# A change to a kernel

A Trainium2 kernel in raw Bass for eight cores. Each change is traced through the code before it is run; then its result is given, and at the end why.

## The inputs

From the reference program:

~~~python
kernel_name = 'mk_seq_postln_d1_jaxref_2048_bd54ba'
def setup_inputs(seed: int = 0):
    np.random.seed(seed)
    _w = jnp.asarray
    def _L0_attn_setup():
        import jax, jax.numpy as jnp
        import numpy as np
        B, T, D = (4, 2048, 2048)
        HS, NH, NG = (128, 16, 4)
        R = NH // NG
        key = jax.random.key(seed)
        ks = jax.random.split(key, 8)
        s = 0.02
        return {'x': jax.random.normal(ks[0], (B, T, D), dtype=jnp.float32), 'WQ': jax.random.normal(ks[1], (HS * NH, D), dtype=jnp.float32) * s, 'bQ': jax.random.normal(ks[2], (HS * NH,), dtype=jnp.float32) * s, 'WK': jax.random.normal(ks[3], (HS * NG, D), dtype=jnp.float32) * s, 'bK': jax.random.normal(ks[4], (HS * NG,), dtype=jnp.float32) * s, 'WV': jax.random.normal(ks[5], (HS * NG, D), dtype=jnp.float32) * s, 'bV': jax.random.normal(ks[6], (HS * NG,), dtype=jnp.float32) * s, 'proj': jax.random.normal(ks[7], (HS * NH, D), dtype=jnp.float32) * s}
    _L0_attn_in = _L0_attn_setup()
    def _L0_ffn_setup():
        import jax, jax.numpy as jnp
        import numpy as np
        HIDDEN = 2048
        INTER = 5632
        B, S = (2, 2048)
        def _ternary(key, shape):
            return jax.random.randint(key, shape, -1, 2).astype(jnp.float32)
        key = jax.random.key(seed)
        ks = jax.random.split(key, 7)
        x = jax.random.normal(ks[0], (B, S, HIDDEN), dtype=jnp.float32)
        gate_w = _ternary(ks[1], (INTER, HIDDEN))
        up_w = _ternary(ks[2], (INTER, HIDDEN))
        down_w = _ternary(ks[3], (HIDDEN, INTER))
        gate_s = jax.random.uniform(ks[4], (INTER,), minval=0.01, maxval=0.1, dtype=jnp.float32)
        up_s = jax.random.uniform(ks[5], (INTER,), minval=0.01, maxval=0.1, dtype=jnp.float32)
        down_s = jax.random.uniform(ks[6], (HIDDEN,), minval=0.01, maxval=0.1, dtype=jnp.float32)
        return {'x': x, 'gate_w': gate_w, 'up_w': up_w, 'down_w': down_w, 'gate_s': gate_s, 'up_s': up_s, 'down_s': down_s}
    _L0_ffn_in = _L0_ffn_setup()
    _d = {
        "L0_attn_x": _L0_attn_in["x"],
        "L0_attn_WQ": _L0_attn_in["WQ"],
        "L0_attn_bQ": _L0_attn_in["bQ"],
        "L0_attn_WK": _L0_attn_in["WK"],
        "L0_attn_bK": _L0_attn_in["bK"],
        "L0_attn_WV": _L0_attn_in["WV"],
        "L0_attn_bV": _L0_attn_in["bV"],
        "L0_attn_proj": _L0_attn_in["proj"],
        "L0_ffn_gate_w": _L0_ffn_in["gate_w"],
        "L0_ffn_up_w": _L0_ffn_in["up_w"],
        "L0_ffn_down_w": _L0_ffn_in["down_w"],
        "L0_ffn_gate_s": _L0_ffn_in["gate_s"],
        "L0_ffn_up_s": _L0_ffn_in["up_s"],
        "L0_ffn_down_s": _L0_ffn_in["down_s"],
    }
    _x0 = _d["L0_attn_x"]
    _d["L0_attn_x"] = jax.random.normal(jax.random.fold_in(jax.random.key(seed), 1), (2, 4096, 2048), dtype=_x0.dtype)
    del _x0
    return _d
~~~

## The kernel

This version passes the check below. Parts that the changes do not touch are left out, as marked.

~~~python
import math
import numpy as np
import ml_dtypes
import concourse.bass as bass
import concourse.mybir as mybir
from concourse.bass_utils import run_bass_kernel_spmd
F32 = mybir.dt.float32
BF16 = mybir.dt.bfloat16
AF = mybir.ActivationFunctionType
OP = mybir.AluOpType
AX = mybir.AxisListType
D = 2048
CT = 16
DQ = 512
T = 4096
NQ = 1024
NT = 8
IT = 44
HI = 6
# ... lines 20 to 24 left out
class Prog:
# ... lines 26 to 36 left out
    def op(self, eng, fn, waits=(), inc=True):
        name = self.sem(self.own[eng]) if inc else None
        self.q[eng].append((fn, [w for w in waits if w is not None], name, 1))
# ... lines 40 to 43 left out
    def pe(self, fn, waits=(), inc=False):
        return self.op("tensor", fn, waits, inc)
    def ve(self, fn, waits=(), inc=True):
        return self.op("vector", fn, waits, inc)
    def se(self, fn, waits=(), inc=True):
        return self.op("scalar", fn, waits, inc)
    def dma(self, eng, fn, sem, waits=()):
        name = self.sem(sem)
        self.q[eng].append((fn, [w for w in waits if w is not None], name, 16))
        self.cnt[name] += 16
        return (name, self.cnt[name])
    def wait(self, eng, waits):
        self.q[eng].append((None, [w for w in waits if w is not None], None, 0))
    def emit(self):
        with self.nc.Block() as blk:
            for eng, items in self.q.items():
                def body(e, items=items):
                    seen = {}
                    for fn, waits, name, k in items:
                        for s, v in waits:
# ... lines 64 to 73 left out
def build_program():
# ... lines 75 to 77 left out
    xT = din("xT", [NT, 128, CT, 512])
# ... lines 79 to 81 left out
    wvd = din("wvd", [128, CT, DQ])
# ... lines 83 to 90 left out
    gsd = din("gsd", [128, IT])
    usd = din("usd", [128, IT])
    dsd = din("dsd", [1, D])
    mskd = din("mskd", [128, 512], BF16)
    idbd = din("idbd", [128, 128], BF16)
    outd = nc.dram_tensor("outd", [NQ, D], F32, kind="ExternalOutput").ap()
    x1fd = nc.dram_tensor("x1fd", [NQ, D], F32, kind="Internal").ap()
    out_r = outd.rearrange("(q p) o -> q p o", p=128)
    x1f_r = x1fd.rearrange("(q p) o -> q p o", p=128)
    x1f_c = x1fd.rearrange("(q p) o -> p q o", p=128)
    def sb(name, shape, dt, kb):
        return nc.alloc_sbuf_tensor_at(name, [128] + shape, dt, offset=BASE + int(kb * KB))
    kT = [sb("kT%d" % j, [4, 512], BF16, 80 + 8 * j) for j in range(HI)]
    vv = [sb("vv%d" % j, [4, 512], BF16, kb) for j, kb in enumerate((84, 92, 100, 108, 116, 124, 16, 20))]
    wkn = sb("wkn", [4, D], BF16, 0)
    qw = sb("qw", [CT, 256], BF16, 24)
    wk = sb("wk", [CT, DQ], BF16, 0)
    wv = sb("wv", [CT, DQ], BF16, 64)
# ... lines 109 to 115 stand in the diff
    qn = sb("qn", [DQ], BF16, 205)
    LSC = sb("lsc", [4, 512], F32, 24)
    LPP = [sb("lpp0", [4, 512], BF16, 184), sb("lpp1", [3, 512], BF16, 188)]
    LZN = sb("lzn", [512], BF16, 191)
    USC = sb("usc_", [8, 512], F32, 152)
    UPP = sb("upp", [8, 512], BF16, 184)
    UZN = sb("uzn", [512], BF16, 78)
    x1b = sb("x1b", [D], BF16, 74)
    y1 = [sb("y1%d" % i, [D], F32, kb) for i, kb in enumerate((168, 176, 152, 160))]
    pt = [sb("pt%d" % i, [4, 128], BF16, 192 + i) for i in range(4)]
    zT = [sb("zT%d" % i, [4, 128], BF16, 196 + i) for i in range(4)]
    x1T = [sb("x1T0", [CT, 512], BF16, 0), sb("x1T1", [CT, 512], BF16, 16)]
    gu = [sb("gu%d" % i, [2, CT, 128], BF16, 32 + 8 * i) for i in range(4)]
    hT = [sb("hT0", [IT, 512], BF16, 64), sb("hT1", [IT, 512], BF16, 108)]
    dT = [sb("dT%d" % i, [4, 512], BF16, 152 + 4 * i) for i in range(8)]
    sil = [sb("sil%d" % i, [512], F32, 200 + 2 * i) for i in range(2)]
    y2 = sb("y2", [NT, D], F32, 0)
    x1r = sb("x1r", [NT, 512], F32, 184)
    dsb = [sb("dsb0", [512], F32, 200), sb("dsb1", [512], F32, 202)]
    bvb = sb("bvb", [DQ], F32, 200)
    bqb = sb("bqb", [DQ], F32, 202)
    msk = sb("msk", [512], BF16, 204)
    o = 206.0
    def small(name, shape, dt=F32, size=4):
        nonlocal o
        t = sb(name, shape, dt, o)
        o += -(-math.prod(shape) * size // 32) * 32 / KB
        return t
    gsc = small("gsc", [IT])
    usc = small("usc", [IT])
    bkc = small("bkc", [4])
    bkh = small("bkh", [4, 2], BF16, 2)
# ... lines 148 to 151 left out
    mx = small("mx", [2, 8])
    nmx = small("nmx", [NT])
    sm = small("sm", [NT, 2])
    rec = small("rec", [NT])
    st = small("st", [2, 4, 6])
    mv = small("mv", [2, 2])
# ... lines 158 to 164 stand in the diff
    bank = [nc.alloc_psum_tensor("pb%d" % i, [128, 512], F32) for i in range(8)]
    bankb = [b[:].bitcast(BF16) for b in bank]
    P = Prog(nc)
    bf = [None] * 8
    t_wk, t_wv = [None] * CT, [None] * CT
    t_x = [[None] * CT for _ in range(NT)]
    def load_piece(dst, src, lo, hi, sem, table, waits=()):
        tk = P.dma("gpsimd", lambda e: e.dma_start(out=dst[:, lo:hi, :], in_=src[:, lo:hi, :]),
                   sem, waits)
        for ct in range(lo, hi):
# ... lines 175 to 188 stand in the diff
    const("bkc", bkc[:], bkd)
    const("bvb", bvb[:], bvr.broadcast_to([128, DQ]), [t_x[0][4]])
    const("bqr", stg[0][:], bqr.unsqueeze(0).broadcast_to([128, 4, DQ]), [t_x[1][15]])
    for nm, dst, src in (("bq16", bq16[:], bqd), ("idb", idb[:], idbd), ("msk", msk[:], mskd),
                         ("gsc", gsc[:], gsd), ("usc", usc[:], usd)):
        const(nm, dst, src)
# ... lines 195 to 198 left out
    def stage(src, table, i, dst, b, gate=None):
        tl = P.dma("sync", lambda e: e.dma_start(out=stg[b][:], in_=src), "stg%d" % b,
                   [t_stg[b], gate])
        fold_q.append((b, tl, table, i, dst))
    def fold():
        b, tl, table, i, dst = fold_q.pop(0)
        t1 = P.ve(lambda e: e.tensor_add(stg[b][:, 0:2, :], stg[b][:, 0:2, :], stg[b][:, 2:4, :]),
                  [tl])
        t_stg[b] = table[i] = P.ve(
# ... lines 208 to 210 left out
    def stage_wq(b, gate=None):
        nonlocal n_wq
        i = n_wq
        n_wq += 1
        stage(wqd[i], t_wq, i, wqs[:, i, :], b, gate)
# ... lines 216 to 222 left out
        for _ in range(n):
# ... lines 224 to 228 left out
    def folds_pj(n):
        for _ in range(n):
            b = fold()
            if n_pj < 16 and b < 2:
                stage_pj(b)
    t_kT = [[None] * 4 for _ in range(NT)]
    t_vv = [None] * 32
    t_own = [None] * 6
    t_qT = [None] * NT
    t_kv = [None] * NT
    def evac_k(j, dq, bk, tm):
        t_kT[j][dq] = bf[bk] = P.se(lambda e: e.activation(
            out=kT[j][:, dq, :], in_=bank[bk][:], func=AF.Identity,
            bias=bkc[:, dq:dq + 1]), [tm, t_c["bkc"]])
    def evac_v(j, sv, bk, tm):
        t_vv[j * 4 + sv] = bf[bk] = P.ve(lambda e: e.tensor_add(
# ... lines 245 to 255 stand in the diff
            tm = mm_k(j, dq, ct, bk, [t_x[j][ct], bf[bk] if ct == 0 else None], ct == CT - 1)
        evac_k(j, dq, bk, tm)
    def v_group(j, sv, bk):
        for ct in range(CT):
# ... lines 260 to 290 stand in the diff
                tm = P.pe(lambda e, ct=ct, dq=dq: e.matmul(
                    bank[dq][:], wqs[:, ct, dq * 128:(dq + 1) * 128], xown[:, ct, :],
                    start=(ct == 0), stop=(ct == CT - 1)),
                    [t_wq[ct], t_own[3], bf[dq]] if ct == 0 else [t_wq[ct]], ct == CT - 1)
                if ct == CT - 1:
                    t_qT[0] = bf[dq] = P.se(lambda e, dq=dq: e.activation(
                        out=qT[:, dq, 0:512], in_=bank[dq][:], func=AF.Identity,
                        bias=bqc[:, dq:dq + 1]), [tm, t_bqc])
        for i in range(1, 4):
            t_qT[i] = t_qT[0]
    t_qn = [None] * NT
# ... lines 302 to 308 stand in the diff
                start=(ct == 0), stop=(ct == CT - 1)),
                [bf[bk], t_wq[CT - 1], t_own[5]] if ct == 0 else (), ct == CT - 1)
        if i > 5:
            t_kv[i] = tm
        t_qn[i] = bf[bk] = P.ve(lambda e: e.tensor_add(qn[:], bank[bk][:], bqb[:]),
                                [tm, t_bqb, t_qn_free])
    def q_turn(i, bk):
        nonlocal t_qn_free
        for dq in range(4):
            tm = P.pe(lambda e, dq=dq: e.transpose(
                bankb[bk][:, dq * 128:(dq + 1) * 128], qn[:, dq * 128:(dq + 1) * 128],
                idb[:]), [bf[bk], t_qn[i], t_c["idb"]] if dq == 0 else (), dq == 3)
        t_qn_free = tm
# ... lines 322 to 343 stand in the diff
            t_bqc = P.ve(lambda e: e.tensor_reduce(bqc[:], bq16[:], axis=AX.X, op=OP.add),
                         [t_c["bq16"]])
            t_bqb = t_stg[0] = P.ve(
                lambda e: e.tensor_add(bqb[:], stg[0][:, 0, :], stg[0][:, 1, :]), [t])
            stage_wq(0)
        if j < 5:
            folds_wq([0, 3, 4, 4, 5][j])
        if j == 5:
            load_x(6, [t_kv[4], t_own[4], t_wq[14]])
            load_x(7, [t_kv[5], t_own[5]])
            t_wkn = [P.dma("gpsimd", lambda e, h=h: e.dma_start(
# ... lines 355 to 359 left out
    place = {i: m for m, i in enumerate(order)}
# ... lines 361 to 364 left out
    t_zn_free = None
    t_pt = [None] * 4
    t_zT = [None] * 4
    t_zTr = [None] * NT
    t_exp = [None] * NT
# ... lines 370 to 380 stand in the diff
                    bank[6][:, 2 * (i - HI):2 * (i - HI) + 2], qT[:, g, i * 128:(i + 1) * 128],
                    bkh[:, g, :], start=(g == 0), stop=(g == 3)),
                    [bf[6], t_bkh, t_qT[6], t_qT[7]] if i == 6 and g == 0 else (), i == 7 and g == 3)
        t_qb = bf[6] = P.ve(lambda e: e.tensor_reduce(
            qb[:], bank[6][:, 0:4].rearrange("p (i h) -> p i h", i=2), axis=AX.X, op=OP.add), [tm])
        for h in range(8):
            bk = (0, 1, 7)[h % 3]
            for d in (2 * h, 2 * h + 1):
                for g in range(4):
                    tm = P.pe(lambda e, d=d, g=g, bk=bk: e.matmul(
                        bank[bk][:, (d % 2) * 256:(d % 2 + 1) * 256],
                        wkn[:, g, d * 128:(d + 1) * 128], qT[:, g, HI * 128:NQ],
                        start=(g == 0), stop=(g == 3)),
                        [bf[bk], *t_wkn, t_qT[6], t_qT[7]] if d % 2 == 0 and g == 0 else (),
                        d % 2 == 1 and g == 3)
            dst = qw[:, 2 * h:2 * h + 2, :].rearrange("p d t -> p (d t)")
            if h % 2 == 0:
                t_a = bf[bk] = P.se(lambda e, dst=dst, bk=bk: e.activation(
                    out=dst, in_=bank[bk][:], func=AF.Copy), [tm, t_sc["l"]])
            else:
                t_b = bf[bk] = P.ve(lambda e, dst=dst, bk=bk: e.tensor_copy(dst, bank[bk][:]),
                                    [tm, t_sc["l"]])
        t_qw = t_a
        t_qw2.append(t_b)
    t_z = [None] * NT
    t_zn = [None] * NT
    t_x1b = [None] * NT
    t_xb_free = None
    t_st1 = [None] * NT
# ... lines 410 to 415 stand in the diff
    def sc_of(i):
        return (USC, "u") if i > 3 else (LSC, "l")
    def pp_of(i):
        return (UPP, "u") if i > 3 else (LPP[(3 - i) % 2], (3 - i) % 2)
    buf1 = [0, 1, 0, 1, 0, 1, 2, 3]
    def load_xq(m):
        i, b = order[m], buf1[m]
        w = [t_st1[order[m - 2]], t_x1b[order[m - 2]]] if 2 <= m < 6 else ([t_stg[b]] if m < 2 else [t_exp[4][-1]])
        t_xq[i] = P.dma("sync", lambda e: e.dma_start(out=y1[b][:], in_=xq[i]), "xq%d" % b,
                        [t for t in w if t is not None])
    def scores(i):
# ... lines 427 to 433 stand in the diff
                for dq in range(4):
                    tm = P.pe(lambda e, c=c, dq=dq, bk=bk: e.matmul(
                        bank[bk][:], qT[:, dq, i * 128:(i + 1) * 128], kT[c][:, dq, :],
                        start=(dq == 0), stop=(dq == 3 and c < i)),
                        [bf[bk], t_qT[i], t_kT[c][3]] if dq == 0 else (), dq == 3 and c < i)
# ... lines 439 to 445 stand in the diff
                tm = P.pe(lambda e, bk=bk: e.matmul(
                    bank[bk][:], idb[:], msk[:], start=False, stop=True), [t_c["msk"], t_c["idb"]], True)
            tv = bf[bk] = P.ve(lambda e, c=c, bk=bk: e.tensor_scalar(
                out=buf[:, i - c, :], in0=bank[bk][:],
                scalar1=qb[:, i - HI:i - HI + 1] if c >= HI else 0.0, scalar2=None,
                op0=OP.add, op1=OP.max, accum_out=mx[:, b, c:c + 1]),
                [tm, t_sc.get(key), t_qb if c >= HI else None])
        tn = P.ve(lambda e: e.tensor_reduce(
            nmx[:, i:i + 1], mx[:, b, 0:i + 1], axis=AX.X, op=OP.max, negate=True), [tv])
        t_nm[i] = tn
        t_last_sc[i] = tm
    def softmax(i):
        buf, key = sc_of(i)
        pb, pkey = pp_of(i)
        tn = t_nm[i]
        n = i + 1
        cuts = [(0, (n + 1) // 2, 0), ((n + 1) // 2, n, 1)] if n > 2 else [(0, n, 0)]
        te = []
        for lo, hi, h in cuts:
            te.append(P.se(lambda e, lo=lo, hi=hi, h=h: e.activation(
                out=pb[:, lo:hi, :], in_=buf[:, lo:hi, :], func=AF.Exp,
                bias=nmx[:, i:i + 1], scale=1.0, accum_out=sm[:, i, h:h + 1]), [tn, t_pp.get(pkey)]))
        t_sc[key] = te[-1]
        t_exp[i] = [te[0] if p < cuts[0][1] else te[-1] for p in range(n)]
    def turn_p(i, c):
        nonlocal nt, npt
        pb, pkey = pp_of(i)
        bk = T_BANKS[nt % len(T_BANKS)]
        nt += 1
        r = npt % 4
        npt += 1
        for j in range(4):
            tm = P.pe(lambda e, j=j: e.transpose(
                bankb[bk][:, j * 128:(j + 1) * 128], pb[:, i - c, j * 128:(j + 1) * 128], idb[:]),
                [bf[bk], t_exp[i][i - c]] if j == 0 else (), j == 3)
        t_pp[pkey] = tm
        tv = bf[bk] = P.se(lambda e: e.activation(
# ... lines 483 to 494 stand in the diff
                r, tv = ready[m - 2]
                for j in range(4):
                    first, last = m == 2 and j == 0, m == len(cs) + 1 and j == 3
                    tm = P.pe(lambda e, c=c, r=r, j=j, first=first, last=last: e.matmul(
                        bank[Z_BANK][:], pt[r][:, j, :], vv[c][:, j, :],
                        start=first, stop=last),
                        [tv, t_vv[c * 4 + 3], bf[Z_BANK] if first else None] if j == 0 else (), j == 3)
                t_pt[r] = tm
            if m in hooks:
                hooks[m]()
        t_z[i] = tm
        zn = UZN if i > 3 else LZN
        t_zn[i] = bf[Z_BANK] = P.ve(lambda e: e.tensor_copy(zn[:], bank[Z_BANK][:]),
                                    [tm, t_zn_free])
# ... lines 509 to 511 left out
        bk = T_BANKS[nt % len(T_BANKS)]
# ... lines 513 to 520 left out
    def reciprocal(i):
        if i > 1:
            t1 = P.ve(lambda e: e.tensor_scalar(
                out=rec[:, i:i + 1], in0=sm[:, i, 0:1], scalar1=sm[:, i, 1:2], scalar2=RSQ,
                op0=OP.add, op1=OP.mult), [t_exp[i][-1]])
        else:
            t1 = P.ve(lambda e: e.tensor_scalar(
                out=rec[:, i:i + 1], in0=sm[:, i, 0:1], scalar1=RSQ, scalar2=None,
                op0=OP.mult), [t_exp[i][-1]])
        t_rec[i] = P.ve(lambda e: e.reciprocal(rec[:, i:i + 1], rec[:, i:i + 1]), [t1])
    def project(i, c, pb):
        b, h = buf1[place[i]], place[i] % 2
        if c == 0:
            reciprocal(i)
        for d in range(4):
            tm = P.pe(lambda e, d=d: e.matmul(
                bank[pb][:], zT[i % 4][:, d, :], pjs[:, d, c * 512:(c + 1) * 512],
                start=(d == 0), stop=(d == 3)),
                [bf[pb], t_zTr[i], t_pj[4 * c + 3]] if d == 0 else (), d == 3)
        ty = bf[pb] = P.ve(lambda e: e.scalar_tensor_tensor(
# ... lines 541 to 550 stand in the diff
                out=ve_[:, h:h + 1], in0=mv[:, h, 1:2], scalar1=float(EPS), scalar2=None, op0=OP.add),
                [t1])
    def norm_a(i):
        b, h = buf1[place[i]], place[i] % 2
        t1 = P.se(lambda e: e.activation(out=lnv[:, h:h + 1], in_=ve_[:, h:h + 1], func=AF.Ln), [t_stat[i]])
        t1 = P.se(lambda e: e.activation(out=rstd[:, h:h + 1], in_=lnv[:, h:h + 1], func=AF.Exp,
                                         scale=-0.5), [t1])
        t_n[i] = P.ve(lambda e: e.tensor_scalar(
            out=y1[b][:], in0=y1[b][:], scalar1=mv[:, h, 0:1], scalar2=rstd[:, h:h + 1],
            op0=OP.subtract, op1=OP.mult), [t1])
        t_st1[i] = P.dma("sync", lambda e: e.dma_start(out=x1f_r[i], in_=y1[b][:]), "x1f%d" % b, [t_n[i]])
    def norm_b(i):
        m, b = place[i], buf1[place[i]]
        t_x1b[i] = P.se(lambda e: e.activation(out=x1b[:], in_=y1[b][:], func=AF.Copy),
                        [t_n[i], t_xb_free])
        if m + 2 < 6:
            load_xq(m + 2)
    def turn_x1(i):
        nonlocal nt, t_xb_free
        for h in range(2):
            bk = T_BANKS[nt % len(T_BANKS)]
            nt += 1
            for d in range(8):
                tm = P.pe(lambda e, d=d, h=h, bk=bk: e.transpose(
                    bankb[bk][:, d * 128:(d + 1) * 128],
                    x1b[:, (h * 8 + d) * 128:(h * 8 + d + 1) * 128], idb[:]),
                    [bf[bk], t_x1b[i]] if d == 0 else (), d == 7)
            src = bankb[bk].rearrange("p (d t) -> p d t", d=8)
            dst = x1T[i // 4][:, h * 8:h * 8 + 8, (i % 4) * 128:(i % 4 + 1) * 128]
            if h == 0:
                ta = bf[bk] = P.se(lambda e, dst=dst, src=src: e.activation(
                    out=dst, in_=src, func=AF.Copy), [tm])
            else:
                tb = bf[bk] = P.ve(lambda e, dst=dst, src=src: e.tensor_copy(dst, src), [tm])
        t_xb_free = tm
        t_x1T[i] = [ta, tb]
# ... lines 587 to 591 left out
    t_h = [[None, None] for _ in range(IT)]
    nu = 0
    def load_gu(it, waits=()):
        nonlocal ngu
        s = ngu % 4
        ngu += 1
        gu_at[it] = (s, P.dma("gpsimd", lambda e: e.dma_start(out=gu[s][:], in_=gud[it]),
                              "gu%d" % s, list(waits) + [t_gu_free[s]]))
    def half(it, tch, w, bk, more=()):
        s, tg = gu_at[it]
        xw = [t for i in range(4 * tch, 4 * tch + 4) for t in t_x1T[i]]
        for ct in range(CT):
            tm = P.pe(lambda e, ct=ct: e.matmul(
                bank[bk][:], gu[s][:, w, ct, :], x1T[tch][:, ct, :],
                start=(ct == 0), stop=(ct == CT - 1)),
                [tg, bf[bk]] + xw if ct == 0 else (), ct == CT - 1)
        t_gu_free[s] = tm
        return tm
    def unit(it, tch, gb, ub, more=(), between=()):
        nonlocal nu
        s = nu % 2
        nu += 1
        tm = half(it, tch, 0, gb)
        ta = bf[gb] = P.se(lambda e: e.activation(
            out=sil[s][:], in_=bank[gb][:], func=AF.Silu, scale=gsc[:, it:it + 1]),
            [tm, t_sil[s], t_c["gsc"], *more])
        for fn in between:
            fn()
        tm = half(it, tch, 1, ub)
        t_h[it][tch] = bf[ub] = t_sil[s] = P.ve(lambda e: e.scalar_tensor_tensor(
            out=hT[tch][:, it, :], in0=bank[ub][:], scalar=usc[:, it:it + 1],
# ... lines 623 to 634 stand in the diff
    scores(2)
    softmax(2)
    folds_pj(1)
    q_turn(4, 5)
# ... lines 639 to 644 stand in the diff
    scores(1)
    softmax(1)
    folds_pj(1)
# ... lines 648 to 653 stand in the diff
    values(1)
    q_tile(7, 1)
    folds_pj(1)
    scores(0)
    softmax(0)
    folds_pj(1)
    turn_z(1)
# ... lines 661 to 666 stand in the diff
    v_group(7, 3, 0)
    turn_z(0)
    query_keys()
    folds_pj(2)
    load_xq(0)
    load_xq(1)
    FIRST = 6
    u_more = [t_vv[31], t_qn[7]]
    def part(i, c, pb):
        return lambda: project(i, c, pb)
    prev = None
    for i, lo in ((7, 3), (6, 2), (5, 1), (4, 0)):
        scores(i)
        if i == 6:
            for it in range(4):
                load_gu(it, [t_last_sc[6]] if it == 0 else ())
        if prev is not None:
            turn_x1(lo + 1)
        softmax(i)
        if prev is not None:
            turn_z(prev)
# ... lines 688 to 694 stand in the diff
    load_xq(7)
    T_BANKS.remove(7)
    project(7, 0, 0)
    project(7, 1, 1)
# ... lines 699 to 721 stand in the diff
    att_end = [w for i in range(NT) for w in t_x1T[i]] + [t_st1[i] for i in (7, 6, 5, 4)]
    ring = [0, 1, 2, 3, 4, 5, 6, 7]
    nr = 0
    seq = [(2, 1), (3, 1), (4, 1), (5, 1)]
    again = [0, 1]
    for it in range(FIRST, IT):
        seq += [(it, 1), (it, 0)]
        if it in (12, 20):
            seq.append(((it - 12) // 8, 1))
    loads = [s[0] for n, s in enumerate(seq) if n >= 4 and s[1] == 1]
    t_dT = [None] * 44
    t_dT_free = [None] * 44
    def load_dT(s, waits):
        t_dT[s] = P.dma("gpsimd", lambda e: e.dma_start(out=dT[s % 8][:], in_=dnd[s // 11, s % 11]),
                        "dT%d" % (s % 8), waits)
    left = {}
    for it, h in seq:
        left[it] = left.get(it, 0) + 1
    for n, (it, h) in enumerate(seq):
        unit(it, h, ring[nr % 8], ring[(nr + 1) % 8], att_end if n == 0 else ())
        nr += 2
        left[it] -= 1
        if left[it] == 0 and loads:
            load_gu(loads.pop(0))
        if (it, h) == (16, 0):
            for s in range(8):
                load_dT(s, att_end)
    t_ds = [None] * 4
    t_add = [None] * NT
    t_x1r = None
    t_out = []
    gate_end = [t_h[IT - 1][0], t_h[IT - 1][1]]
    def down(ch):
        nonlocal t_x1r
        t_ds[ch] = P.dma("sync", lambda e, ch=ch: e.dma_start(
            out=dsb[ch % 2][:], in_=dsd[:, ch * 512:(ch + 1) * 512].broadcast_to([128, 512])),
            "ds%d" % (ch % 2), [t_add[NT - 1]] if ch >= 2 else gate_end)
# ... lines 759 to 768 stand in the diff
        for it in range(cut):
            s = ch * 11 + it // 4
            for tt in range(NT):
                hw = t_h[IT - 5] if it == 0 else (t_h[IT - 1] if it == IT - 4 else [])
                tm = mm(tt, it, [t_dT[s], bf[tt] if it == 0 else None, *hw], it % 4 == 3 and tt == NT - 1)
            if it % 4 == 3:
                t_dT_free[s] = tm
                if s + 8 < 44:
# ... lines 777 to 797 stand in the diff
                t1 = P.se(lambda e, tt=tt: e.activation(
# ... lines 799 to 814 stand in the diff
            if s + 8 < 44:
                load_dT(s + 8, [tm])
        if ch < 3:
            for tt in range(NT):
                t_add[tt] = P.ve(lambda e, tt=tt: e.tensor_add(
                    y2[:, tt, ch * 512:(ch + 1) * 512], y2[:, tt, ch * 512:(ch + 1) * 512],
                    x1r[:, tt, :]), [t_st[tt], t_x1r])
                P.ve(lambda e, tt=tt: e.bn_stats(
# ... lines 823 to 829 stand in the diff
    b, cc = c // 4, c % 4
    return b, (np.arange(NT)[:, None] * 512 + cc * 128 + np.arange(128)[None, :]).reshape(-1)
def kernel(L0_attn_x, L0_attn_WQ, L0_attn_bQ, L0_attn_WK, L0_attn_bK,
           L0_attn_WV, L0_attn_bV, L0_attn_proj, L0_ffn_gate_w, L0_ffn_up_w,
           L0_ffn_down_w, L0_ffn_gate_s, L0_ffn_up_s, L0_ffn_down_s):
# ... lines 835 to 842 left out
    wvd = con(WV.reshape(DQ, CT, 128).transpose(2, 1, 0))
    wknd = con(WK.reshape(4, 128, D).transpose(1, 0, 2))
    wqd = con(WQ.reshape(4, DQ, CT, 128).transpose(2, 3, 0, 1))
    prd = con(proj.reshape(4, 4, 128, 4, 512).transpose(1, 3, 2, 0, 4))
    g4 = arr(L0_ffn_gate_w).reshape(IT, 128, CT, 128).transpose(0, 3, 2, 1)
# ... lines 848 to 871 left out
        in_maps.append(dict(shared, xT=xTc, xq=con(x[b][own].reshape(NT, 128, D)), mskd=con(m)))
# ... lines 873 to 879 left out
~~~

## The check

Each version is built for the chip and then run in the instruction-level simulator with its race detector on. The run must end, and the outputs must be finite and agree with the reference within bounds. A version can fail by a data race, a semaphore race, a deadlock, NaN or inf, wrong values, a read of memory that it has not written, or a refusal by the build. The simulator fills memory that was never written with NaN and refuses most reads of bytes that still belong to an earlier tile.

## Change 1, to the kernel above

~~~diff
--- before.py
+++ after.py
@@ -109,7 +109,8 @@
     wqs = sb("wqs", [CT, DQ], BF16, 152)
     xown = sb("xown", [CT, 512], BF16, 16)
     xown4 = [sb("xown4", [CT, 128], BF16, 192), sb("xown5", [CT, 128], BF16, 196)]
-    xch = [sb("xch0", [CT, 512], BF16, 32), sb("xch1", [CT, 512], BF16, 48)]
+    xch = [sb("xch%d" % i, [CT, 512], BF16, kb) for i, kb in enumerate((32, 48, 128))]
+    XB = [0, 1, 2, 1, 0, 1, 0, 1]
     stg = [sb("stg%d" % i, [4, 512], F32, 168 + 8 * i) for i in range(3)]
     pjs = sb("pjs", [4, D], BF16, 128)
     qT = sb("qT", [4, NQ], BF16, 144)
@@ -158,7 +159,7 @@
     ve_ = small("vpe", [2])
     lnv = small("lnv", [2])
     rstd = small("rstd", [2])
-    st2 = sb("st2", [NT, 4, 6], F32, 204)
+    st2 = sb("st2", [NT, 5, 6], F32, 204)
     mv2 = sb("mv2", [NT, 2], F32, 205)
     lv2 = sb("lv2", [NT, 3], F32, 205.25)
     assert o <= 207.8
@@ -175,14 +176,16 @@
             table[ct] = tk
     def load_x(j, waits):
         for p in range(4):
-            load_piece(xch[j % 2], xT[j], 4 * p, 4 * p + 4, "x%d_%d" % (j % 2, p), t_x[j],
+            load_piece(xch[XB[j]], xT[j], 4 * p, 4 * p + 4, "x%d_%d" % (XB[j], p), t_x[j],
                        waits if p == 0 else ())
     cuts0 = [0, 2, 4, 8, 12, 14, 16]
     for p, (lo, hi) in enumerate(zip(cuts0, cuts0[1:])):
         load_piece(wk, wkd, lo, hi, "wk%d" % p, t_wk)
         load_piece(xch[0], xT[0], lo, hi, "xa%d" % p, t_x[0])
-        load_piece(wv, wvd, lo, hi, "wv%d" % p, t_wv)
-    load_x(1, [t_wk[14]])
+    load_x(1, [t_wk[8]])
+    for p in range(4):
+        load_piece(wv, wvd, 4 * p, 4 * p + 4, "wv%d" % p, t_wv, [t_x[0][15]])
+    load_x(2, [t_wv[7]])
     t_c = {}
     def const(nm, dst, src, waits=()):
         t_c[nm] = P.dma("sync", lambda e: e.dma_start(out=dst, in_=src), "c_" + nm, waits)
@@ -245,11 +248,11 @@
             vv[j][:, sv, :], bank[bk][:], bvb[:]), [tm, t_c["bvb"]])
     def mm_k(j, dq, ct, bk, waits, inc):
         return P.pe(lambda e: e.matmul(
-            bank[bk][:], wk[:, ct, dq * 128:(dq + 1) * 128], xch[j % 2][:, ct, :],
+            bank[bk][:], wk[:, ct, dq * 128:(dq + 1) * 128], xch[XB[j]][:, ct, :],
             start=(ct == 0), stop=(ct == CT - 1)), waits, inc)
     def mm_v(j, sv, ct, bk, waits, inc):
         return P.pe(lambda e: e.matmul(
-            bank[bk][:], xch[j % 2][:, ct, sv * 128:(sv + 1) * 128], wv[:, ct, :],
+            bank[bk][:], xch[XB[j]][:, ct, sv * 128:(sv + 1) * 128], wv[:, ct, :],
             start=(ct == 0), stop=(ct == CT - 1)), waits, inc)
     def k_group(j, dq, bk):
         for ct in range(CT):
@@ -260,31 +263,27 @@
             tm = mm_v(j, sv, ct, bk, [t_wv[ct], t_x[j][ct], bf[bk] if ct == 0 else None], ct == CT - 1)
         evac_v(j, sv, bk, tm)
         t_kv[j] = tm
-    def k_outer(j):
-        for lo in range(0, CT, 4):
-            for dq in range(4):
-                for ct in range(lo, lo + 4):
-                    tm = mm_k(j, dq, ct, dq, [t_x[j][ct], bf[dq] if ct == 0 else None], ct == CT - 1)
-                if lo + 4 == CT:
-                    evac_k(j, dq, dq, tm)
     def own_copy(j):
         dst = xown[:, :, j * 128:(j + 1) * 128] if j < 4 else xown4[j - 4][:]
-        t_own[j] = P.ve(lambda e: e.tensor_copy(dst, xch[j % 2][:, :, 0:128]),
+        t_own[j] = P.ve(lambda e: e.tensor_copy(dst, xch[XB[j]][:, :, 0:128]),
                         [t_x[j][ct] for ct in range(CT)])
-    def kv_first():
-        for lo, hi in zip(cuts0, cuts0[1:]):
+    def k_outer(j, cuts, b0):
+        for lo, hi in zip(cuts, cuts[1:]):
             for dq in range(4):
                 for ct in range(lo, hi):
-                    tm = mm_k(0, dq, ct, dq, [t_wk[ct], t_x[0][ct]], ct == CT - 1)
+                    tm = mm_k(j, dq, ct, b0 + dq, [t_wk[ct], t_x[j][ct]], ct == CT - 1)
                 if hi == CT:
-                    evac_k(0, dq, dq, tm)
+                    evac_k(j, dq, b0 + dq, tm)
+    def v_outer(j, b0):
+        for lo in range(0, CT, 4):
             for sv in range(4):
-                for ct in range(lo, hi):
-                    tm = mm_v(0, sv, ct, 4 + sv, [t_wv[ct]], ct == CT - 1)
-                if hi == CT:
-                    evac_v(0, sv, 4 + sv, tm)
-        t_kv[0] = tm
-        own_copy(0)
+                for ct in range(lo, lo + 4):
+                    tm = mm_v(j, sv, ct, b0 + sv, [t_wv[ct], bf[b0 + sv] if ct == 0 else None],
+                              ct == CT - 1)
+                if lo + 4 == CT:
+                    evac_v(j, sv, b0 + sv, tm)
+        t_kv[j] = tm
+        own_copy(j)
     def q_batch():
         for ct in range(CT):
             for dq in range(4):
@@ -302,7 +301,7 @@
     t_qn_free = None
     t_bqb = None
     def q_tile(i, bk):
-        src = xown4[i - 4][:] if i < 6 else xch[i % 2][:, :, 0:128]
+        src = xown4[i - 4][:] if i < 6 else xch[XB[i]][:, :, 0:128]
         for ct in range(CT):
             tm = P.pe(lambda e, ct=ct: e.matmul(
                 bank[bk][:], src[:, ct, :], wqs[:, ct, :],
@@ -322,22 +321,26 @@
         t_qT[i] = bf[bk] = P.se(lambda e: e.activation(
             out=qT[:, :, i * 128:(i + 1) * 128],
             in_=bankb[bk][:, 0:512].rearrange("p (d t) -> p d t", d=4), func=AF.Copy), [tm])
-    kv_first()
-    stage_wq(1, t_x[1][15])
+    k_outer(0, cuts0, 0)
+    k_outer(1, [0, 4, 8, 12, 16], 4)
+    v_outer(0, 0)
+    stage_wq(1, t_wv[15])
     stage_wq(2)
     t_wkn = None
     for j in range(1, HI):
-        if j < 5:
-            load_x(j + 1, [t_kv[j - 1], t_own[j - 1]])
-        if j == 1:
-            k_outer(j)
-        else:
+        if 1 < j < 5:
+            u = (None, None, 1, 0, 3)[j]
+            load_x(j + 1, [t_kv[u], t_own[u]])
+        if j > 1:
             for dq in range(4):
                 k_group(j, dq, dq)
         tk = t_kT[j][3]
-        for sv in range(4):
-            v_group(j, sv, 4 + sv)
-        own_copy(j)
+        if j == 1:
+            v_outer(1, 4)
+        else:
+            for sv in range(4):
+                v_group(j, sv, 4 + sv)
+            own_copy(j)
         if j == 1:
             t = P.ve(lambda e: e.tensor_add(stg[0][:, 0:2, :], stg[0][:, 0:2, :], stg[0][:, 2:4, :]),
                      [t_c["bqr"]])
@@ -370,11 +373,11 @@
     t_nm = [None] * NT
     t_last_sc = [None] * NT
     t_qw = t_qb = None
+    t1 = P.ve(lambda e: e.tensor_copy(bkh[:, :, 0], bkc[:]), [t_c["bkc"]])
+    t_bkh = P.ve(lambda e: e.tensor_sub(bkh[:, :, 1], bkc[:], bkh[:, :, 0]), [t1])
     t_qw2 = []
     def query_keys():
         nonlocal t_qw, t_qb
-        t1 = P.ve(lambda e: e.tensor_copy(bkh[:, :, 0], bkc[:]), [t_c["bkc"]])
-        t_bkh = P.ve(lambda e: e.tensor_sub(bkh[:, :, 1], bkc[:], bkh[:, :, 0]), [t1])
         for i in (6, 7):
             for g in range(4):
                 tm = P.pe(lambda e, i=i, g=g: e.matmul(
@@ -410,6 +413,7 @@
     t_xq = [None] * NT
     t_x1T = [None] * NT
     t_stat = [None] * NT
+    t_y = [[None] * 4 for _ in range(NT)]
     t_rec = [None] * NT
     t_norm = [None] * NT
     t_n = [None] * NT
@@ -427,7 +431,7 @@
         nonlocal ns
         b = place[i] % 2
         buf, key = sc_of(i)
-        for c in range(i, -1, -1):
+        for c in [c for c in range(i, -1, -1) if c < HI] + [c for c in range(i, -1, -1) if c >= HI]:
             bk = S_BANKS[ns % 2]
             ns += 1
             if c < HI:
@@ -439,7 +443,7 @@
             else:
                 for ct in range(CT):
                     tm = P.pe(lambda e, c=c, ct=ct, bk=bk: e.matmul(
-                        bank[bk][:], qw[:, ct, (i - HI) * 128:(i - HI + 1) * 128], xch[c % 2][:, ct, :],
+                        bank[bk][:], qw[:, ct, (i - HI) * 128:(i - HI + 1) * 128], xch[XB[c]][:, ct, :],
                         start=(ct == 0), stop=(ct == CT - 1 and c < i)),
                         [bf[bk], t_qw, *t_qw2, t_x[c][15]] if ct == 0 else (), ct == CT - 1 and c < i)
             if c == i:
@@ -483,12 +487,15 @@
             out=pt[r][:].rearrange("p j t -> p (j t)"), in_=bankb[bk][:, 0:512], func=AF.Copy),
             [tm, t_pt[r]])
         return r, tv
+    turned = {}
+    def turn_ahead(i):
+        turned[i] = [turn_p(i, c) for c in range(i, max(i - 3, -1), -1)]
     def values(i, hooks=None):
         hooks = hooks or {}
         cs = list(range(i, -1, -1))
-        ready = {}
+        ready = dict(enumerate(turned.get(i, [])))
         for m in range(len(cs) + 2):
-            if m < len(cs):
+            if m < len(cs) and m not in ready:
                 ready[m] = turn_p(i, cs[m])
             if m >= 2:
                 c = cs[m - 2]
@@ -541,10 +548,14 @@
             out=y1[b][:, c * 512:(c + 1) * 512], in0=bank[pb][:], scalar=rec[:, i:i + 1],
             in1=y1[b][:, c * 512:(c + 1) * 512], op0=OP.mult, op1=OP.add),
             [tm, t_rec[i], t_xq[i]])
-        ts = P.ve(lambda e: e.bn_stats(out=st[:, h, c, :], in_=y1[b][:, c * 512:(c + 1) * 512]),
-                  [ty])
         t_zT[i % 4] = tm
-        if c == 3:
+        t_y[i][c] = ty
+    def stats(i, cols):
+        b, h = buf1[place[i]], place[i] % 2
+        for c in cols:
+            ts = P.ve(lambda e, c=c: e.bn_stats(out=st[:, h, c, :], in_=y1[b][:, c * 512:(c + 1) * 512]),
+                      [t_y[i][c]])
+        if cols[-1] == 3:
             t1 = P.ve(lambda e: e.bn_aggr(out=mv[:, h, :], in_=st[:, h].rearrange("p a s -> p (a s)")),
                       [ts])
             t_stat[i] = P.ve(lambda e: e.tensor_scalar(
@@ -623,12 +634,12 @@
             in1=sil[s][:], op0=OP.mult, op1=OP.mult), [tm, ta, t_c["usc"], *more])
     v_group(6, 0, 0)
     q_turn(5, 5)
-    folds_pj(1)
     scores(3)
     softmax(3)
-    folds_pj(1)
+    folds_pj(2)
     q_tile(4, 1)
     folds_pj(1)
+    turn_ahead(3)
     v_group(6, 1, 0)
     folds_pj(1)
     values(3)
@@ -639,6 +650,7 @@
     v_group(6, 2, 1)
     folds_pj(1)
     turn_z(3)
+    turn_ahead(2)
     v_group(6, 3, 0)
     folds_pj(1)
     values(2)
@@ -648,6 +660,7 @@
     q_tile(6, 1)
     folds_pj(1)
     turn_z(2)
+    turn_ahead(1)
     v_group(7, 0, 0)
     folds_pj(1)
     q_turn(6, 5)
@@ -661,6 +674,7 @@
     v_group(7, 1, 0)
     folds_pj(1)
     q_turn(7, 5)
+    turn_ahead(0)
     v_group(7, 2, 1)
     folds_pj(1)
     values(0)
@@ -688,7 +702,8 @@
         project(lo, 0, 0)
         project(lo, 1, 1)
         project(lo, 2, 0)
-        values(i, {1: part(lo, 3, 1), i - 1: lambda lo=lo: norm_a(lo),
+        stats(lo, (0, 1, 2))
+        values(i, {1: lambda lo=lo: (project(lo, 3, 1), stats(lo, (3,))), i - 1: lambda lo=lo: norm_a(lo),
                    i + 1: lambda lo=lo: norm_b(lo)})
         prev = i
     load_xq(6)
@@ -699,23 +714,20 @@
     turn_x1(0)
     project(7, 2, 7)
     project(7, 3, 6)
+    stats(7, (0, 1, 2, 3))
     turn_z(4)
     unit(0, 0, 0, 1, u_more, [lambda: norm_a(7)])
     norm_b(7)
     load_gu(4)
-    project(6, 0, 7)
-    project(6, 1, 6)
-    unit(1, 0, 0, 1, u_more, [part(6, 2, 7), part(6, 3, 6), lambda: turn_x1(7), lambda: norm_a(6)])
-    norm_b(6)
-    load_gu(5)
-    project(5, 0, 7)
-    project(5, 1, 6)
-    unit(2, 0, 0, 1, u_more, [part(5, 2, 7), part(5, 3, 6), lambda: turn_x1(6), lambda: norm_a(5)])
-    norm_b(5)
-    project(4, 0, 7)
-    project(4, 1, 6)
-    unit(3, 0, 0, 1, u_more, [part(4, 2, 7), part(4, 3, 6), lambda: turn_x1(5), lambda: norm_a(4)])
-    norm_b(4)
+    for n, i in ((1, 6), (2, 5), (3, 4)):
+        project(i, 0, 7)
+        project(i, 1, 6)
+        unit(n, 0, 0, 1, u_more, [lambda: stats(i, (0, 1)), part(i, 2, 7), part(i, 3, 6),
+                                  lambda: stats(i, (2, 3)), lambda: turn_x1(i + 1),
+                                  lambda: norm_a(i)])
+        norm_b(i)
+        if n == 1:
+            load_gu(5)
     unit(4, 0, 0, 1, u_more)
     turn_x1(4)
     unit(5, 0, 0, 1, u_more)
@@ -759,10 +771,10 @@
         t_x1r = P.dma("sync", lambda e, ch=ch: e.dma_start(
             out=x1r[:], in_=x1f_c[:, :, ch * 512:(ch + 1) * 512]), "x1r",
             [t_st1[i] for i in range(NT)] + (gate_end if ch == 0 else [t_add[NT - 1]]))
-        def mm(tt, it, waits, inc):
+        def mm(tt, it, waits, inc, lo=0, hi=512):
             s = ch * 11 + it // 4
             return P.pe(lambda e: e.matmul(
-                bank[tt][:], hT[tt // 4][:, it, (tt % 4) * 128:(tt % 4 + 1) * 128], dT[s % 8][:, it % 4, :],
+                bank[tt][:, lo:hi], hT[tt // 4][:, it, (tt % 4) * 128:(tt % 4 + 1) * 128], dT[s % 8][:, it % 4, lo:hi],
                 start=(it == 0), stop=(it == IT - 1)), waits, inc)
         cut = 40 if ch < 3 else 16
         tm = None
@@ -777,21 +789,26 @@
                     load_dT(s + 8, [tm])
         t_st = [None] * NT
         for tt in range(NT):
-            for it in range(cut, IT):
-                s = ch * 11 + it // 4
-                hw = t_h[IT - 1] if it == IT - 4 else []
-                tm = mm(tt, it, [t_dT[s], *hw] if it % 4 == 0 else (), it == IT - 1)
-            t_st[tt] = bf[tt] = P.ve(lambda e, tt=tt: e.scalar_tensor_tensor(
-                out=y2[:, tt, ch * 512:(ch + 1) * 512], in0=bank[tt][:], scalar=1.0,
-                in1=dsb[ch % 2][:], op0=OP.mult, op1=OP.mult), [tm, t_ds[ch], *(gate_end if ch == 0 else ())])
+            parts = [(0, 384), (384, 512)] if ch == 3 and tt == NT - 1 else [(0, 512)]
+            for lo, hi in parts:
+                for it in range(cut, IT):
+                    s = ch * 11 + it // 4
+                    hw = t_h[IT - 1] if it == IT - 4 else []
+                    tm = mm(tt, it, [t_dT[s], *hw] if it % 4 == 0 else (), it == IT - 1, lo, hi)
+                c0, c1 = ch * 512 + lo, ch * 512 + hi
+                t_st[tt] = P.ve(lambda e, tt=tt, lo=lo, hi=hi, c0=c0, c1=c1: e.scalar_tensor_tensor(
+                    out=y2[:, tt, c0:c1], in0=bank[tt][:, lo:hi], scalar=1.0,
+                    in1=dsb[ch % 2][:, lo:hi], op0=OP.mult, op1=OP.mult),
+                    [tm, t_ds[ch], *(gate_end if ch == 0 else ())])
+                if ch == 3:
+                    ta = P.ve(lambda e, tt=tt, lo=lo, hi=hi, c0=c0, c1=c1: e.tensor_add(
+                        y2[:, tt, c0:c1], y2[:, tt, c0:c1], x1r[:, tt, lo:hi]), [t_st[tt], t_x1r])
+                    tb = P.ve(lambda e, tt=tt, lo=lo, c0=c0, c1=c1: e.bn_stats(
+                        out=st2[:, tt, 4 if lo else ch, :], in_=y2[:, tt, c0:c1]), [ta])
+            bf[tt] = t_st[tt]
             if ch == 3:
-                ta = P.ve(lambda e, tt=tt: e.tensor_add(
-                    y2[:, tt, ch * 512:(ch + 1) * 512], y2[:, tt, ch * 512:(ch + 1) * 512],
-                    x1r[:, tt, :]), [t_st[tt], t_x1r])
-                tb = P.ve(lambda e, tt=tt: e.bn_stats(
-                    out=st2[:, tt, ch, :], in_=y2[:, tt, ch * 512:(ch + 1) * 512]), [ta])
-                t1 = P.ve(lambda e, tt=tt: e.bn_aggr(
-                    out=mv2[:, tt, :], in_=st2[:, tt].rearrange("p a s -> p (a s)")), [tb])
+                t1 = P.ve(lambda e, tt=tt, n=3 + len(parts): e.bn_aggr(
+                    out=mv2[:, tt, :], in_=st2[:, tt, 0:n, :].rearrange("p a s -> p (a s)")), [tb])
                 t1 = P.ve(lambda e, tt=tt: e.tensor_scalar(
                     out=lv2[:, tt, 0:1], in0=mv2[:, tt, 1:2], scalar1=float(EPS), scalar2=None,
                     op0=OP.add), [t1])
@@ -799,16 +816,28 @@
                     out=lv2[:, tt, 1:2], in_=lv2[:, tt, 0:1], func=AF.Ln), [t1])
                 t1 = P.se(lambda e, tt=tt: e.activation(
                     out=lv2[:, tt, 2:3], in_=lv2[:, tt, 1:2], func=AF.Exp, scale=-0.5), [t1])
-                npart = 4 if tt == NT - 1 else 1
-                w = D // npart
-                for q in range(npart):
-                    tn = P.ve(lambda e, tt=tt, q=q, w=w: e.tensor_scalar(
-                        out=y2[:, tt, q * w:(q + 1) * w], in0=y2[:, tt, q * w:(q + 1) * w],
-                        scalar1=mv2[:, tt, 0:1], scalar2=lv2[:, tt, 2:3],
-                        op0=OP.subtract, op1=OP.mult), [t1])
-                    t_out.append(P.dma("sync", lambda e, tt=tt, q=q, w=w: e.dma_start(
-                        out=out_r[tt][:, q * w:(q + 1) * w], in_=y2[:, tt, q * w:(q + 1) * w]),
-                        "out", [tn]))
+                if tt < NT - 1:
+                    pieces = [(0, D, "vector")]
+                else:
+                    pieces = [(1280, 1664, "scalar"), (0, 640, "vector"), (1664, D, "scalar"),
+                              (640, 1280, "vector")]
+                    tb = P.ve(lambda e, tt=tt: e.tensor_scalar(
+                        out=lv2[:, tt, 0:1], in0=mv2[:, tt, 0:1], scalar1=lv2[:, tt, 2:3],
+                        scalar2=-1.0, op0=OP.mult, op1=OP.mult), [t1])
+                for c0, c1, eng in pieces:
+                    if eng == "vector":
+                        tn = P.ve(lambda e, tt=tt, c0=c0, c1=c1: e.tensor_scalar(
+                            out=y2[:, tt, c0:c1], in0=y2[:, tt, c0:c1],
+                            scalar1=mv2[:, tt, 0:1], scalar2=lv2[:, tt, 2:3],
+                            op0=OP.subtract, op1=OP.mult), [t1])
+                    else:
+                        tn = P.se(lambda e, tt=tt, c0=c0, c1=c1: e.activation(
+                            out=y2[:, tt, c0:c1], in_=y2[:, tt, c0:c1], func=AF.Identity,
+                            scale=lv2[:, tt, 2:3], bias=lv2[:, tt, 0:1]), [tb])
+                    t_out.append(P.dma("sync" if eng == "vector" else "scalar",
+                                       lambda e, tt=tt, c0=c0, c1=c1: e.dma_start(
+                                           out=out_r[tt][:, c0:c1], in_=y2[:, tt, c0:c1]),
+                                       "out" if eng == "vector" else "outs", [tn]))
         s0 = ch * 11 + cut // 4
         for s in range(s0, ch * 11 + 11):
             t_dT_free[s] = tm
@@ -823,7 +852,7 @@
                     out=st2[:, tt, ch, :], in_=y2[:, tt, ch * 512:(ch + 1) * 512]), [t_add[tt]])
     for ch in range(4):
         down(ch)
-    P.wait("sync", [t_out[-1]])
+    P.wait("sync", [t_out[-1], t_out[-2]])
     P.emit()
     return nc
 def rows(c):
~~~

### Trace

1. The hunks in order.
   - `xch` gains a third slot at 128 KB, with the slot map `XB`.
   - `st2` goes from 4 to 5 records.
   - The opening loads are reordered: x1 waits on `t_wk[8]`, wv comes in four pieces, x2 is early.
   - `mm_k`/`mm_v` index through `XB`.
   - `kv_first` becomes `k_outer`/`v_outer` over banks 0-3 and 4-7.
   - `q_tile` indexes through `XB`.
   - The main loop's `load_x` takes its waits from `u`.
   - The `bkh` arithmetic is hoisted.
   - `t_y` is added.
   - `scores` visits c < 6 first.
   - `turn_ahead` pre-fills up to three `pt` slots.
   - `stats` is split from `project`.
   - One `folds_pj(1)` moves from before `scores(3)` to after `softmax(3)`.
   - The tail units become a loop.
   - The last down tile is split at column 384.
   - The last output is shared with ScalarE and a "scalar" DMA under "outs", and the final wait changes.

2. Slot 2 of `xch` is 16*512*2 = 16 KB, 128-144 KB. `vv[5]` ends at 128 and `qT` starts at 144. Only `pjs` overlaps. Could a `pjs` fold overwrite x2? Its readers are `k_group(2)`, `v_group(2)` and `own_copy(2)`. The folds that write `pjs` are VectorE work queued after `evac_v(2, 3)`, which waits for the last PE read, and after the `t_qn[5]` add, which waits for PE work that itself waited for `t_own[5]` and so covers `own_copy(2)` too. This closes.

3. Reuse of the other slots:
   - x3 goes to slot 1 with u=1, waiting on `t_kv[1], t_own[1]`.
   - x4 goes to slot 0 with u=0.
   - x5 goes to slot 1 with u=3.
   - x6 goes to slot 0 after `t_kv[4]`, and x7 to slot 1 after `t_kv[5]`.

   Each names the slot's preceding tenant. Semaphores `x1_p` and `x0_p` are reused only after PE has waited for the earlier load, so no two in-flight loads share one.

4. Start of the program. `k_outer(0, cuts0, 0)` opens banks 0-3 and `k_outer(1, ..., 4)` opens 4-7, all unused before. `v_outer(0, 0)` waits `bf[0..3]`, set by `evac_k(0)`. `v_outer(1, 4)` waits `bf[4..7]`. `k_group(2, 0, 0)` then waits the `evac_v(0)` token. The gpsimd order x0, x1, wv, x2 waits only on earlier loads. There is no cycle.

5. `scores(7)` visits 5,4,3,2,1,0,7,6 and `scores(6)` visits 5..0,6. The last tile of 7 is c=6, where `c < i` gives the increment. The last of 6 is the mask matmul, which also increments. So `t_last_sc[6]` still covers every `xch` read before `gu` lands on 32-64 KB. `mx` columns are all written by VectorE before `nmx`. Sound.

6. `turn_ahead(3)` turns c=3,2,1 into three slots and `values(3)` adds c=0 in the fourth. Each write waits `t_pt[r]` and each bank waits `bf`. Every `turn_ahead(i)` follows `softmax(i)`. Sound.

7. The moved fold. Question: which staging buffer does the first `folds_pj` read? Wq staging starts with buffers 1, 2, 0, and `folds_wq` runs 3+4+4+5 = 16 times. Folds therefore take 1,2,0 cyclically: fold 13 is buffer 1 and restages the sixteenth wq piece; fold 14 is buffer 2, 15 is 0, 16 is 1. If those three stage projection pieces, the queue at the main section is 2,0,1. The body of `folds_wq` is left out. However, the guard `b < 2` in `folds_pj` has a purpose only if buffer 2 is in that queue. The count also fits: 3 staged, then folds 2 to 14 restage 13, making 16. The printed `folds_pj` calls total 16.

8. Does that matter? `stg[2]` is 184-192 KB. `softmax(3)` takes `LPP[(3-3)%2]`, which is `lpp0` at 184-188 KB. Before, the fold stood ahead of the VectorE work of `scores(3)`, and the Exp waits `tn`, so the fold was ordered first. Now it is queued after `tn`. The Exp waits `[tn, t_pp.get(0)]`, the second being None. The fold waits `[tl]` only. ScalarE writes 184-188 KB while VectorE reads and writes the same bytes through `stg[2][:, 0:2, :]`. No wait stands between them in either direction. This is an unordered pair, subject to the inference of step 7.

9. `stats` follows each `t_y`, and `norm_a` waits `t_stat`. The loop closures in the tail run within their iteration, so `i` is current. `st2` is 8*5*6*4 = 960 bytes at 204 KB, below `mv2` at 205. These close.

10. The split of the last tile. For ch=3, tt=7 the parts are (0,384) and (384,512) of `bank[7]`. Trip 1 runs `it` 16..43 on columns 0-383, then VectorE's `scalar_tensor_tensor` reads `bank[tt][:, 0:384]` after `tm`. Trip 2 issues matmuls into columns 384-511 of the same bank at once. Their waits are `[t_dT[s], *hw]`, and none is the new `t_st[7]`; `bf[tt]` is set only after both parts. PE therefore writes bank 7 while VectorE reads bank 7, same partitions, disjoint columns. The Trainium skill's PSUM page says a TensorE write and a VectorE read on one bank and quadrant collide even at disjoint columns, and that guarding must be by bank. The 28 narrow matmuls easily overlap a 384-element read.

11. Accumulation there: `start` was set at it=0 on the full bank, and the second part has no `start`, so its bits stay set. Sums are right apart from the collision. The 384/128 statistics rely on `bn_aggr` weighting by count; the Trainium skill does not say.

12. The last output: the bias -mean*rstd goes in `lv2[:, 7, 0:1]` after Ln has read it, since `t1` is the later Exp. The four pieces 0-640, 640-1280, 1280-1664, 1664-2048 cover the row. `t_out[-1]` is a sync DMA and `t_out[-2]` a scalar one, the last of each semaphore. Sound.

13. Two unordered pairs stand: the fold of `stg[2]` against the Exp into `lpp0`, met first, and bank 7 shared by PE and VectorE at the end, fully printed. Both are data races, and both precede any comparison of values. The forecast is a data race report; the remaining doubt is the unseen `folds_wq` body and whether the detector counts by bank.

Verdict before the run: it fails with a data race (chance of passing: 10 in 100).

### Result

The version failed with a data race.

~~~text
RaceCondition: Single-core race (core 0)
WRITE(lpp0_75) without proper synchronization with prior op WRITE(stg2_70) that updates stg2 to 96, but this WRITE only waited on stg2 >= 80. The prior op is SDMA packets on HWDGE queue of SP (qSPDynamicHW) engines 0,1,2,3,4,5,6,7,8,9,10,11,12,13,14,15 (#24 on engine 0).
Prior Instruction I-184 :  SP DMACopy out=[dt.float32@stg2_70_set:[[2048, 128], [1, 2048]]] in=[dt.float32@prd_set:[[2048, 128], [1, 2048]]] queue=qSPDynamicHW mode=Copy oob_is_err=True cce_op=AluOpType.bypass single_packet=False ant_dge_precooked=True  update:S[stg2]+=16
Current Instruction I-585 : ACT Activation out=[dt.bfloat16@lpp0_75_set:[[2048, 128], [1, 1024]], dt.float32@sm_129_set+6:[[16, 128], [1, 1]]] in=[dt.float32@lsc_74_set:[[2048, 128], [1, 1024]], dt.float32@nmx_128_set+3:[[8, 128], [1, 1]], 1, 0] func=ActivationFunctionType.Exp  update:S[se]++1
~~~

## Trying a fix

Steps 7 and 8: `stg2 to 96` is the sixth load of buffer 2, the `prd` piece that the moved fold consumes; `lpp0` is the Exp's output. Putting one fold back before `scores(3)` orders both. Step 10's bank 7 pair gets its missing wait too, on `t_st[tt]`.

~~~diff
--- before.py
+++ after.py
@@ -635,7 +635,8 @@
     v_group(6, 0, 0)
     q_turn(5, 5)
+    folds_pj(1)
     scores(3)
     softmax(3)
-    folds_pj(2)
+    folds_pj(1)
     q_tile(4, 1)
     folds_pj(1)
@@ -795,5 +796,5 @@
                     s = ch * 11 + it // 4
                     hw = t_h[IT - 1] if it == IT - 4 else []
-                    tm = mm(tt, it, [t_dT[s], *hw] if it % 4 == 0 else (), it == IT - 1, lo, hi)
+                    tm = mm(tt, it, [t_dT[s], t_st[tt], *hw] if it % 4 == 0 else (), it == IT - 1, lo, hi)
                 c0, c1 = ch * 512 + lo, ch * 512 + hi
                 t_st[tt] = P.ve(lambda e, tt=tt, lo=lo, hi=hi, c0=c0, c1=c1: e.scalar_tensor_tensor(
~~~

The fold waits for the load and precedes `tn` on VectorE, so the Exp that waits `tn` follows both; the fold total stays 16. In the split tile `t_st[7]` is None for the first part and the first evacuation for the second, which depends on no later matmul, so no cycle arises. The remaining doubt is a later fault hidden by the first, chiefly the unequal records given to `bn_aggr`. Chance of passing: 77 in 100.

The patched version stopped with an error in the simulator.

~~~text
RuntimeError: I-7678: start=False matmul into pb7 outside an open accumulation group in that PSUM bank (none started, already stopped, or the data belongs to another group): missing start=True?
~~~

### A second try, on top of the first

The first fault is gone: the race on `lpp0` no longer shows, and one that it hid now does. Only the last tile gets two parts. The first part's matmul at `it` 43 has `stop` on bank `pb7`, closing the group opened at `it` 0. The second part starts at `it` 16 with `start` false, so its first matmul, likely I-7678, finds the group already stopped. Step 11 asked only about the written bits. `start` there would lose the sum over `it` 0 to 15; a later `stop` would let VectorE read while the group is open. One full-width pass before the loop over parts closes the group once and supersedes the added wait on `t_st[tt]`. The split evacuation, the fifth record and the split output stay; no other printed group is stopped twice.

~~~diff
--- before.py
+++ after.py
@@ -792,9 +792,9 @@
         for tt in range(NT):
             parts = [(0, 384), (384, 512)] if ch == 3 and tt == NT - 1 else [(0, 512)]
+            for it in range(cut, IT):
+                s = ch * 11 + it // 4
+                hw = t_h[IT - 1] if it == IT - 4 else []
+                tm = mm(tt, it, [t_dT[s], *hw] if it % 4 == 0 else (), it == IT - 1)
             for lo, hi in parts:
-                for it in range(cut, IT):
-                    s = ch * 11 + it // 4
-                    hw = t_h[IT - 1] if it == IT - 4 else []
-                    tm = mm(tt, it, [t_dT[s], t_st[tt], *hw] if it % 4 == 0 else (), it == IT - 1, lo, hi)
                 c0, c1 = ch * 512 + lo, ch * 512 + hi
                 t_st[tt] = P.ve(lambda e, tt=tt, lo=lo, hi=hi, c0=c0, c1=c1: e.scalar_tensor_tensor(
~~~

Each bank again has one group, begun at `it` 0 and stopped at `it` 43 on all 512 columns. Both evacuations of bank 7 wait for the final `tm`, so no matmul of that tile runs beside them. The cost is the overlap of the last 128 columns' matmuls with the first evacuation. What remains is whether `bn_aggr` weights the 384 and 128 column records by count, and the new ScalarE output path. Chance of passing: 85 in 100.

The patched version passed the check.

The run confirms both patches together (the patched version was not run on a chip). They cure the fold's race and the closed group; no run tested the bank 7 conflict alone. The narrow matmuls go. "The cost is the overlap of the last 128 columns' matmuls with the first evacuation" holds against change 1 but not against the first try, whose wait on `t_st[tt]` had already given that overlap up; what the second try gives up is the overlap with the first part's `tensor_add` and `bn_stats`.

## Why change 1 failed

The deciding rule comes from the code and the message: two accesses to overlapping bytes, by different engines or by an engine and a DMA, at least one of them a write, need an order between them, here a wait chain. Before the change `folds_pj(1)` stood ahead of `scores(3)`, so `tn` carried both the load and the fold to the Exp. The code shows a chip could be harmed, because exponentials and projection weights can overwrite each other or be read mixed (not run).

The second fault has its own rule, from the simulator's message: for matmuls written as these are, one with `start` false needs a group still open in its bank. Before the change full-width matmuls opened that group once, at `it` 0, and stopped it once, at `it` 43. By the Trainium skill's PSUM page the stop flag changes nothing on a chip, so the sums would have gone on there. The collision of step 10 is what a chip would meet at that place.

The trace in hindsight. The forecast was right, and step 8 decided it. The message names the load that feeds the fold, a pair the step left out; both lose their order through the same move.

Step 7 rested on the left-out body of `folds_wq`. The source `prd` and the two counts bear out its reading that a projection piece sat in buffer 2.

Step 2 is false in "Only `pjs` overlaps": `hT[1]` at 108-152 KB also covers slot 2 of `xch`, though it is written long after x2 has been read.

Step 11 checked the start flag and the written bits of the split tile, but not the `stop` that its first part carries. "Sums are right apart from the collision" therefore missed the refusal that the first try's run showed.

Step 10's bank 7 conflict is a real hazard by the PSUM page, never run to a report here. The patched version does not have it, since both evacuations wait for the tile's last matmul.

To carry over. When staging work moves past a softmax in a kernel with hand-placed buffers, list the byte ranges that its load and fold touch. Then check that the next access to those bytes still waits, directly or through other tokens, for both. When a matmul group is split by columns within one bank, check its `stop` as well as its `start`, and order another engine's reads of that bank against the matmuls of the later parts.
